# A change to a kernel

A Trainium2 kernel in Tile for eight cores. Each change is traced through the code before it is run; then its result is given, and at the end why.

## The inputs

From the reference program:

~~~python
kernel_name = 'mk_vit_tower_postln_d1_tok_img512_r4_fbab72'
~~~

The reference program's inputs, by name, type and shape, before any split over the cores:

~~~text
x: bfloat16 [64, 84, 84, 3]
L0_tok_conv_w: bfloat16 [16, 16, 15, 128]
L0_tok_conv_b: bfloat16 [128]
L0_tok_gamma: bfloat16 [128]
L0_tok_beta: bfloat16 [128]
L0_tok_dense_w: bfloat16 [128, 128]
L0_tok_dense_b: bfloat16 [128]
L0_attn_K1_w: bfloat16 [128, 128]
L0_attn_K1_b: bfloat16 [128]
L0_attn_Q1_w: bfloat16 [128, 128]
L0_attn_K2_w: bfloat16 [128, 128]
L0_attn_K2_b: bfloat16 [128]
L0_attn_Q2_w: bfloat16 [128, 128]
L0_attn_V_w: bfloat16 [128, 128]
L0_attn_lambda_q1: bfloat16 [8, 1]
L0_attn_lambda_k1: bfloat16 [8, 1]
L0_attn_lambda_q2: bfloat16 [8, 1]
L0_attn_lambda_k2: bfloat16 [8, 1]
L0_attn_gn_w: bfloat16 [128]
L0_attn_gn_b: bfloat16 [128]
L0_attn_out_w: bfloat16 [128, 128]
L0_attn_out_b: bfloat16 [128]
L0_ffn_gfc1_w: bfloat16 [128, 128]
L0_ffn_gfc1_b: bfloat16 [128]
L0_ffn_gfc2_w: bfloat16 [8, 128]
L0_ffn_gfc2_b: bfloat16 [8]
L0_ffn_W1: bfloat16 [512, 128]
L0_ffn_b1: bfloat16 [512]
L0_ffn_W2: bfloat16 [128, 512]
L0_ffn_b2: bfloat16 [128]
L0_ffn_ln_g: bfloat16 [128]
L0_ffn_ln_b: bfloat16 [128]
L0_ffn_tv_W1: bfloat16 [8, 512, 128]
L0_ffn_tv_b1: bfloat16 [8, 512]
L0_ffn_tv_W2: bfloat16 [8, 128, 512]
L0_ffn_tv_b2: bfloat16 [8, 128]
L0_ffn_tv_ln_g: bfloat16 [8, 128]
L0_ffn_tv_ln_b: bfloat16 [8, 128]
~~~

## The kernel

This version passes the check below.

~~~python
import contextlib
import concourse.bass as bass
from concourse import mybir
from concourse.libnrt import PhysicalAddress
from concourse.replica_groups import logical_to_physical_core_id
from concourse.kernels.custom_comms.operand import get_peer_info
BF = mybir.dt.bfloat16
F32 = mybir.dt.float32
ACT = mybir.ActivationFunctionType
ALU = mybir.AluOpType
AX = mybir.AxisListType
def input_shard_spec():
    c8 = ("core_a", "core_b", "hbm")
    return {"x": (c8, None, None, None), "L0_ffn_tv_W1": (c8, None, None), "L0_ffn_tv_W2": (c8, None, None)}
def _t(h):
    return h[tuple(slice(None) for _ in h.shape)]
def _d(h, offset, dims):
    return bass.AP(_t(h).tensor, offset, [list(d) for d in dims])
def kernel(tc, ins, outs):
    nc = tc.nc
    I = lambda n: ins[n]
    out = outs[0]
    with tc.sbuf_pool(name="sb", bufs=1) as sb, tc.psum_pool(name="ps", bufs=1) as ps:
        ncnt = [0]
        def S(shape, dt, name):
            return sb.tile(shape, dt, name=name)
        def PB(bank, shape, dt, name):
            ncnt[0] += 1
            return ps.tile(shape, dt, name=f"{name}_{ncnt[0]}", offset=2048 * bank)
        def after(*ins):
            es = contextlib.ExitStack()
            for i in ins:
                es.enter_context(tc.issue_after(i.ins))
            return es
        nc.scalar.preload_act_table_set("natural_log_exp_and_others")
        xt = S([40, 5 + 18 * 252], BF, "xt")
        onesq = S([128, 512], BF, "onesq")
        nc.vector.memset(onesq[:], 1.0)
        nc.vector.memset(xt[0:8, 0:257], 0.0)
        wc = S([128, 2, 5, 384], BF, "wc")
        nc.sync.dma_start(out=xt[8:40, 2:4541], in_=_d(I("x"), 15 * 252 - 3, [[4032, 4], [21168, 8], [1, 4539]]))
        nc.sync.dma_start(out=xt[0:8, 257:4541], in_=_d(I("x"), 0, [[21168, 8], [1, 4284]]))
        wb = S([96, 5, 384], BF, "wb")
        for h in range(2):
            nc.sync.dma_start(
                out=wc[:, h, :, :],
                in_=_d(I("L0_tok_conv_w"), h * 128 * 1920, [[1920, 128], [1, 1920]]),
            )
        nc.sync.dma_start(out=wb[:], in_=_d(I("L0_tok_conv_w"), 5 * 16 * 1920, [[1920, 96], [1, 1920]]))
        xq = S([40, 18, 54], BF, "xq")
        SL = {2: 0, 3: 1, 4: 2, 0: 3}
        xqc = S([40, 4, 976], BF, "xqc")
        nc.vector.memset(xqc[:, :, 972:976], 0.0)
        wrm = PB(7, [128, 512], F32, "wrm")
        for i in range(7):
            nc.tensor.matmul(wrm[:], onesq[:, 0:128], onesq[:], start=True, stop=True)
        nc.tensor.matmul(wrm[:, 0:320], onesq[:, 0:128], onesq[:, 0:320], start=True, stop=True)
        ident = S([128, 128], BF, "ident")
        nc.gpsimd.memset(ident[:], 1.0)
        nc.gpsimd.affine_select(out=ident[:], in_=ident[:], compare_op=ALU.is_equal, fill=0.0, base=0,
                                pattern=[[-1, 128]], channel_multiplier=1)
        PBASE = 56
        pm = S([128, 336], BF, "pm")
        nc.vector.memset(pm[:], 0.0)
        nc.vector.tensor_copy(
            pm[:, PBASE:PBASE + 144].rearrange("p (a b) -> p a b", a=8)[:, :, 0:16],
            ident[:].rearrange("p (a b) -> p a b", a=8),
        )
        zt = S([128, 8, 32], BF, "zt")
        qt = S([128, 2, 8, 32], BF, "qt")
        vbd = S([128, 8, 2, 4, 16], BF, "vbd")
        nc.vector.memset(zt[:], 0.0)
        nc.vector.memset(qt[:], 0.0)
        nc.vector.memset(vbd[:], 0.0)
        zer = S([128, 128], BF, "zer")
        nc.vector.memset(zer[:], 0.0)
        cbc = S([128, 1], BF, "cbc")
        nc.gpsimd.dma_start(out=cbc[:], in_=_d(I("L0_tok_conv_b"), 0, [[1, 128], [1, 1]]))
        vec = S([8, 128], BF, "vec")
        for i, n in enumerate(["L0_tok_dense_b", "L0_attn_out_b", "L0_tok_conv_b", "L0_tok_gamma", "L0_tok_beta",
                               "L0_attn_gn_w", "L0_attn_gn_b", "L0_ffn_gfc1_b"]):
            nc.gpsimd.dma_start(out=vec[i:i + 1, :], in_=_d(I(n), 0, [[128, 1], [1, 128]]))
        wn = S([128, 8, 128], BF, "wn")
        wnames = ["L0_attn_Q1_w", "L0_attn_Q2_w", "L0_attn_K1_w", "L0_attn_K2_w", "L0_attn_V_w", "L0_attn_out_w", "L0_ffn_gfc1_w"]
        dw = S([128, 128], BF, "dw")
        nc.sync.dma_start(out=dw[:], in_=_t(I("L0_tok_dense_w")))
        for i, n in enumerate(wnames):
            nc.sync.dma_start(out=wn[:, i, :], in_=_t(I(n)))
        nc.sync.dma_start(out=wn[0:8, 7, :], in_=_t(I("L0_ffn_gfc2_w")))
        w1n = S([128, 2, 4, 128], BF, "w1n")
        w2n = S([128, 2, 512], BF, "w2n")
        nc.sync.dma_start(out=w1n[:, 0, :, :], in_=_d(I("L0_ffn_tv_W1"), 0, [[512, 128], [1, 512]]))
        nc.sync.dma_start(out=w2n[:, 0, :], in_=_d(I("L0_ffn_tv_W2"), 0, [[512, 128], [1, 512]]))
        nc.sync.dma_start(out=w1n[:, 1, :, :], in_=_d(I("L0_ffn_W1"), 0, [[512, 128], [1, 512]]))
        nc.sync.dma_start(out=w2n[:, 1, :], in_=_t(I("L0_ffn_W2")))
        cen = S([128, 128], BF, "cen")
        nc.gpsimd.tensor_scalar_add(cen[:], ident[:], -1.0 / 128.0)
        lamr = S([1, 4, 8], BF, "lamr")
        for i, n in enumerate(["L0_attn_lambda_q1", "L0_attn_lambda_q2", "L0_attn_lambda_k1", "L0_attn_lambda_k2"]):
            nc.gpsimd.dma_start(out=lamr[:, i, :], in_=_d(I(n), 0, [[8, 1], [1, 8]]))
        gb2c = S([8, 1], BF, "gb2c")
        gb2r = S([1, 8], BF, "gb2r")
        nc.gpsimd.dma_start(out=gb2r[:], in_=_d(I("L0_ffn_gfc2_b"), 0, [[8, 1], [1, 8]]))
        nc.gpsimd.dma_start(out=gb2c[:], in_=_d(I("L0_ffn_gfc2_b"), 0, [[1, 8], [1, 1]]))
        lmul = S([1, 2, 8], F32, "lmul")
        nc.gpsimd.tensor_mul(lmul[:], lamr[:, 0:2, :], lamr[:, 2:4, :])
        sel = S([16, 4, 128], BF, "sel")
        nc.gpsimd.memset(sel[:], 0.0)
        nc.gpsimd.tensor_scalar_mul(sel[:].rearrange("r g (a k) -> r g a k", a=4)[:, :, :, 0:25],
                                    bass.AP(ident[:].tensor, 0, [[ident[:].ap[0][0], 16], [1, 4], [4, 4], [0, 25]]), -1.0)
        tvb1 = S([128, 512], BF, "tvb1")
        tvb2 = S([9, 128], BF, "tvb2")
        tvb2c = S([128, 128], BF, "tvb2c")
        lnt = S([9, 2, 128], BF, "lnt")
        nc.sync.dma_start(out=tvb2[0:8, :], in_=_t(I("L0_ffn_tv_b2")))
        nc.sync.dma_start(out=tvb2[8:9, :], in_=_d(I("L0_ffn_b2"), 0, [[128, 1], [1, 128]]))
        for i, (a, b) in enumerate([("L0_ffn_tv_ln_g", "L0_ffn_ln_g"), ("L0_ffn_tv_ln_b", "L0_ffn_ln_b")]):
            nc.sync.dma_start(out=lnt[0:8, i, :], in_=_t(I(a)))
            nc.sync.dma_start(out=lnt[8:9, i, :], in_=_d(I(b), 0, [[128, 1], [1, 128]]))
        mrow = S([1, 2, 8, 2, 8], BF, "mrow")
        hones = S([128, 64], BF, "hones")
        gmat = S([128, 128], BF, "gmat")
        gx = S([128, 25, 8], BF, "gx")
        coef = S([9, 2, 128], BF, "coef")
        onef = S([1, 128], F32, "onef")
        xb = xt[:].ap[0][0]
        nc.vector.tensor_copy(xq[:], bass.AP(xt[:].tensor, 2 + 48, [[xb, 40], [252, 18], [1, 54]]))
        for j in (0, 3, 4, 2):
            d_ = xqc[:, SL[j], 0:972].rearrange("p (c r x) -> p c r x", c=3, r=18)
            s_ = bass.AP(xt[:].tensor, 2 + 48 * j, [[xb, 40], [1, 3], [252, 18], [3, 18]])
            if j == 0:
                nc.vector.tensor_copy(d_, s_)
                dv_p = nc.vector.memset(d_[:, :, :, 0:1], 0.0)
            elif j == 2:
                with after(dv_p):
                    nc.vector.tensor_copy(d_[:, 0:2], bass.AP(s_.tensor, s_.offset, [[xb, 40], [1, 2], [252, 18], [3, 18]]))
                nc.scalar.activation(d_[:, 2], bass.AP(s_.tensor, s_.offset + 2, [[xb, 40], [252, 18], [3, 18]]), ACT.Copy)
            else:
                nc.scalar.activation(d_, s_, ACT.Copy)
        nc.vector.memset(tvb1[:], 0.0)
        nc.vector.memset(tvb2c[:], 0.0)
        cst = S([128, 128], BF, "cst")
        nc.vector.memset(cst[:], 0.0)
        nc.sync.dma_start(out=tvb1[0:8, :], in_=_t(I("L0_ffn_tv_b1")))
        nc.sync.dma_start(out=tvb1[8:9, :], in_=_d(I("L0_ffn_b1"), 0, [[512, 1], [1, 512]]))
        R0, GR = [-1, 10, 6], [7, 7, 4]
        xka = S([128, 5, 200], BF, "xka")
        xkb = S([128, 4, 200], BF, "xkb")
        xp = PB(0, [128, 2, 1024], BF, "xp")
        def xtr(j, t):
            g, c = divmod(t, 3)
            r, n = R0[g] + 1, GR[g]
            m = 18 * n
            if j == 1:
                src = bass.AP(xq[:].tensor, r * 54 + c, [[xq[:].ap[0][0], 40], [3, m]])
            else:
                m = 128
                k = c * 324 + r * 18
                src = xqc[:, SL[j], k:k + 128]
            bk, tt = (0, t) if t < 5 else (1, t - 5)
            return nc.tensor.transpose(xp[0:m, bk, tt * 200 + j * 40:tt * 200 + j * 40 + 40], src, ident[0:40, 0:40])
        SH = [(0, 0), (0, -1), (0, 1), (-1, 0), (1, 0)]
        fp = [PB(4 + g, [128, 384], F32, "fp") for g in range(3)]
        we = [S([128, 384], BF, f"we{g}") for g in range(3)]
        M = [128, 128, 72]
        P0 = [0, 8, 5]
        WS = [wc[:, 0], wc[:, 1], wb[:]]
        pe_x = []
        def fold(g, i0, i1):
            k = 96 if g == 2 else 128
            for i in range(i0, i1):
                a, b = SH[i]
                off = PBASE + (R0[g] - P0[g] - a) * 18 - 1 - b
                pe_x[:] = [nc.tensor.matmul(fp[g][0:M[g], :], pm[0:k, off:off + M[g]], WS[g][:, i, :], start=(i == 0), stop=(i == 4))]
        for j in (1, 3, 0, 4, 2):
            with after(*pe_x):
                for t in range(9):
                    x_ = xtr(j, t)
            pe_x[:] = [x_]
        dv_xk = nc.vector.tensor_copy(xka[0:126, 0:5, :], xp[0:126, 0, 0:1000].rearrange("p (t c) -> p t c", t=5))
        nc.scalar.activation(xkb[0:126, 0:1, :], xp[0:126, 1, 0:200].rearrange("p (t c) -> p t c", t=1), ACT.Copy)
        nc.scalar.activation(xkb[0:72, 1:4, :], xp[0:72, 1, 200:800].rearrange("p (t c) -> p t c", t=3), ACT.Copy)
        with after(dv_xk):
            nc.vector.memset(mrow[:], 0.0)
            mv_ = mrow[:].rearrange("p m a b c -> p m (a b c)").rearrange("p m (a t d) -> p m a t d", a=4, t=2)
            for m in range(2):
                nc.vector.memset(mv_[:, m, :, m, :], 1.0)
            nc.vector.memset(hones[:], 0.0)
            for a in range(4):
                nc.vector.memset(hones[32 * a:32 * a + 25, 16 * a:16 * a + 16], 1.0)
            nc.vector.memset(gmat[:], 0.0)
            for g in range(4):
                nc.vector.memset(gmat[32 * g:32 * g + 32, 32 * g:32 * g + 32], 1.0)
        for g in range(3):
            with after(*pe_x):
                fold(g, 0, 5)
            if g == 1:
                dv_w1 = nc.vector.tensor_copy(we[g][0:M[g]], fp[g][0:M[g]])
            else:
                nc.scalar.activation(we[g][0:M[g]], fp[g][0:M[g]], ACT.Copy)
        with after(dv_w1):
            nc.vector.memset(gx[:], 1.0)
            for i, (ce, cb) in enumerate([(0.030029296875, 0.76171875), (0.03 - 0.030029296875, 0.76 - 0.76171875)]):
                nc.vector.memset(coef[:, i], ce)
            nc.vector.memset(onef[:], 1.0)
            at0 = S([128, 2, 2, 4, 32], BF, "at0")
            nc.vector.memset(at0[:], 0.0)
        pq = []
        def P(f, *a, **k):
            with after(*pq):
                pq[:] = [f(*a, **k)]
            return pq[0]
        MM, TR = nc.tensor.matmul, nc.tensor.transpose
        cp = PB(3, [128, 512], F32, "cp")
        yp = PB(7, [128, 200], F32, "yp")
        wp = PB(2, [128, 8, 128], BF, "wp")
        wpk = PB(1, [128, 2, 128], BF, "wpk")
        wqk = S([128, 2, 8, 2, 16], BF, "wqk")
        def wqk_copy(u):
            nc.vector.tensor_copy(wqk[:, u].rearrange("p h m d -> p m h d"), (wp, wpk)[u][:, 0:2, :].rearrange("p m (h d) -> p m h d", h=8))
        for t in range(9):
            g, c = divmod(t, 3)
            K = 18 * GR[g]
            xk = xka[0:K, t, :] if t < 5 else xkb[0:K, t - 5, :]
            P(MM, yp[:], we[g][0:K, c * 128:c * 128 + 128], xk, start=(t == 0), stop=(t == 8))
            if t == 5:
                for i in range(2):
                    P(TR, wp[:, i, :], wn[:, i, :], ident[:])
                wqk_copy(0)
        yb = S([128, 8, 25], BF, "yb")
        ypv = yp[:].rearrange("p (j i b) -> p b i j", j=5, i=5)
        ybv = yb[:].rearrange("p b (i j) -> p b i j", i=5)
        dv_y = nc.vector.tensor_add(ybv, ypv, bass.AP(cbc[:].tensor, 0, [[cbc[:].ap[0][0], 128], [0, 8], [0, 5], [0, 5]]))
        P(MM, cp[:, 272:280], vec[:], ident[0:8, 0:8], start=True, stop=True)
        colb = S([128, 8], BF, "colb")
        ac_c = nc.scalar.activation(colb[:], cp[:, 272:280], ACT.Copy)
        cf = S([128, 8], F32, "cf")
        with after(dv_y):
            dv_z = nc.vector.tensor_copy(cf[:], cp[:, 272:280])
        for i in range(2):
            P(TR, wpk[:, i, :], wn[:, 2 + i, :], ident[:])
        dwp = PB(0, [128, 128], BF, "dwp")
        P(TR, dwp[:], dw[:], ident[:])
        with after(dv_z):
            wqk_copy(1)
        dwT = S([128, 128], BF, "dwT")
        with after(ac_c):
            ac_c = nc.scalar.activation(dwT[:], dwp[:], ACT.Copy)
        yc = PB(4, [128, 200], F32, "yc")
        P(MM, yc[:], cen[:], yb[:].rearrange("p b s -> p (b s)"), start=True, stop=True)
        P(MM, cp[:, 290:291], dw[:], colb[:, 4:5], start=True, stop=True)
        zb = S([128, 1], F32, "zb")
        nc.vector.tensor_add(zb[:], cp[:, 290:291], cf[:, 0:1])
        zbb = S([128, 1], BF, "zbb")
        dq = [nc.vector.tensor_copy(zbb[:], zb[:])]
        aq = []
        def D(f, *a, **k):
            with after(*dq):
                dq[:] = [f(*a, **k)]
            return dq[0]
        def A(*a, **k):
            with after(*aq):
                aq[:] = [nc.scalar.activation(*a, **k)]
            return aq[0]
        sq = S([128, 200], BF, "sq")
        with after(ac_c):
            A(sq[:], yc[:], ACT.Square)
        wcp = PB(1, [128, 512], F32, "wcp")
        P(MM, wcp[:], dwT[:], wqk[:].rearrange("p u h m d -> p (u h m d)"), start=True, stop=True)
        wcq = S([128, 2, 2, 128], BF, "wcq")
        for u in range(2):
            D(nc.vector.tensor_scalar_mul, wcq[:, u].rearrange("p g d -> p (g d)"), wcp[:, 256 * u:256 * u + 256], cf[:, 3:4])
        vp = PB(5, [128, 200], F32, "vp")
        P(MM, vp[:], onesq[:, 0:128], sq[:], start=True, stop=True)
        wd = S([128, 128], BF, "wd")
        A(wd[:], dw[:], ACT.Copy, scale=cf[:, 3:4])
        rs1 = S([128, 200], F32, "rs1")
        A(rs1[:], vp[:], ACT.Ln, bias=1e-3, scale=1.0 / 128.0)
        w_ = wqk[:].rearrange("p u h m d -> p (u h m d)")
        for g in range(2):
            P(MM, cp[:, 284 + g:285 + g], w_[:, g * 128:g * 128 + 128], zbb[:], start=True, stop=True)
        for m in range(2):
            P(MM, cp[:, 286 + m:287 + m], mrow[:, m].rearrange("p a b c -> p (a b c)"), onesq[0:1, 0:1], start=True, stop=True)
        HS = [slice(0, 100), slice(100, 200)]
        yn = S([128, 200], BF, "yn")
        for T in (1, 0):
            A(rs1[:, HS[T]], rs1[:, HS[T]], ACT.Exp, scale=-0.5)
            D(nc.vector.tensor_mul, yn[:, HS[T]], yc[:, HS[T]], rs1[:, HS[T]])
        qkc = S([128, 4], F32, "qkc")
        D(nc.vector.tensor_copy, qkc[:], cp[:, 284:288])
        for i in (4, 5):
            P(TR, wp[:, i, :], wn[:, i, :], ident[:])
        wrest = S([128, 392], BF, "wrest")
        A(wrest[:, 0:256], wp[:, 4:6, :].rearrange("p i d -> p (i d)"), ACT.Copy)
        wv, wo, wg1, wg2 = wrest[:, 0:128], wrest[:, 128:256], wrest[:, 256:384], wrest[:, 384:392]
        for i, (ce, cb) in enumerate([(0.030029296875, 0.76171875), (0.03 - 0.030029296875, 0.76 - 0.76171875)]):
            nc.gpsimd.affine_select(out=coef[:, i], in_=coef[:, i], compare_op=ALU.is_ge, fill=cb, base=7,
                                    pattern=[[0, 128]], channel_multiplier=-1)
        wown = S([128, 8, 128], BF, "wown")
        wbase = S([128, 8, 128], BF, "wbase")
        wall = S([128, 8, 8, 128], BF, "wall")
        def fw_transpose(u, w, bank):
            tw = PB(bank, [128, 4, 128], F32 if w else BF, "tw")
            for ft in range(4):
                if w == 0:
                    P(TR, tw[:, ft, :], w1n[:, u, ft, :], ident[:])
                else:
                    P(MM, tw[:, ft, :], w2n[:, u, :].rearrange("p (f t) -> p t f", t=4)[:, ft, :], cen[:], start=True, stop=True)
            return tw
        for h in range(2):
            tw = PB(6 + h, [128, 2, 128], BF, "tw")
            for i in range(2):
                P(TR, tw[:, i, :], w1n[:, 0, 2 * h + i, :], ident[:])
            if h:
                D(nc.vector.tensor_copy, wown[:, 2:4], tw[:])
            else:
                A(wown[:, 0:2], tw[:], ACT.Copy)
        q0 = PB(2, [128, 2, 200], F32, "q0")
        qk = {1: [PB(g, [128, 2, 100], F32, "qk1")[:] for g in range(2)],
              0: [t.rearrange("p (u s) -> p u s", u=2) for t in (cp[:, 0:200], q0[:, 0, :])]}
        for T in (1, 0):
            for g in range(2):
                for u in range(2):
                    P(MM, qk[T][g][:, u, :], wcq[:, u, g, :], yn[:, HS[T]], start=True, stop=True)
        zp = q0[:, 1, :]
        P(MM, zp, wd[:], yn[:], start=True, stop=True)
        def q_evac(T, g):
            o_, i_ = qt[:, g, 4 * T:4 * T + 4, 0:25], qk[T][g][:, 0, :].rearrange("p (b s) -> p b s", b=4)
            if g == 0:
                D(nc.vector.tensor_add, o_, i_, bass.AP(qkc[:].tensor, 0, [[qkc[:].ap[0][0], 128], [0, 4], [0, 25]]))
            else:
                A(o_, i_, ACT.Identity, bias=qkc[:, 1:2])
        kbd = [S([128, 2, 200], BF, f"kbd{g}") for g in range(2)]
        def k_evac_v(T, g, m, n):
            k_, q_ = qk[T][g][:, 1, :], qkc[:]
            D(nc.vector.tensor_mul, kbd[g][:, m:m + n, HS[T]],
              bass.AP(k_.tensor, k_.offset, [[k_.ap[0][0], 128], [0, n], [1, 100]]),
              bass.AP(q_.tensor, 2 + m, [[q_.ap[0][0], 128], [1, n], [0, 100]]))
        def k_evac_a(T, g, m):
            A(kbd[g][:, m, HS[T]], qk[T][g][:, 1, :], ACT.Copy, scale=qkc[:, 2 + m:3 + m])
        q_evac(1, 0)
        k_evac_v(1, 0, 0, 2)
        q_evac(1, 1)
        k_evac_a(1, 1, 0)
        k_evac_a(1, 1, 1)
        k_evac_v(0, 1, 1, 1)
        q_evac(0, 0)
        k_evac_v(0, 0, 0, 2)
        A(zt[:, :, 0:25], zp.rearrange("p (b s) -> p b s", b=8), ACT.Identity, bias=zb[:, 0:1])
        q_evac(0, 1)
        k_evac_a(0, 1, 0)
        sp = [PB(4 + 2 * h, [128, 2, 512], F32, "sp") for h in range(2)]
        def scores(T, a0, a1):
            for i4 in range(4):
                b = T * 4 + i4
                for hg in range(2):
                    for a in range(a0, a1):
                        o_ = sp[a // 2][32 * i4:32 * i4 + 32, a % 2, T * 100 + hg * 50:T * 100 + hg * 50 + 50]
                        P(MM, o_, qt[32 * a:32 * a + 32, hg, b, :], kbd[hg][32 * a:32 * a + 32, :, b * 25:b * 25 + 25],
                          start=True, stop=True, tile_position=(32 * a, 32 * i4))
        st1 = PB(0, [128, 4, 4, 25], F32, "st1")
        def scores_t(hg):
            for m in range(2):
                for i4 in range(4):
                    b = 4 + i4
                    for a in range(4):
                        e = slice(32 * a, 32 * a + 32)
                        P(MM, st1[32 * a:32 * a + 25, hg * 2 + m, i4, :], kbd[hg][e, m, b * 25:b * 25 + 25],
                          qt[e, hg, b, 0:25], start=False, stop=False, tile_position=(32 * a, 32 * a))
        c2 = S([128, 1], BF, "c2")
        sv = [[t[:, :, T * 100:T * 100 + 100].rearrange("p a (g k) -> p a g k", k=25) for t in sp] for T in range(2)]
        mx0 = S([128, 4, 4, 1], F32, "mx0")
        mx1 = S([128, 16], BF, "mx1")
        mx1v = mx1[:].rearrange("p (a g) -> p a g", a=4)
        mxT = S([16, 128], BF, "mxT")
        e0 = S([128, 4, 4, 25], F32, "e0")
        att = [S([128, 2, 2, 4, 32], BF, "att0"), S([128, 2, 2, 4, 25], BF, "att1")]
        AH = [slice(0, 2), slice(2, 4)]
        scores(1, 0, 4)
        P(MM, st1[:].rearrange("p g i q -> p (g i q)"), zer[:], onesq[:, 0:400], start=True, stop=False)
        for h in range(2):
            D(nc.vector.tensor_reduce, out=mx1v[:, AH[h]], in_=sv[1][h], op=ALU.max, axis=AX.X)
        lexp = S([1, 2, 8], F32, "lexp")
        A(lexp[:], lmul[:], ACT.Exp)
        vps = PB(1, [128, 8, 2, 16], F32, "vps")
        for b in range(8):
            for a in range(4):
                P(MM, vps[32 * a:32 * a + 32, b], zt[:, b, :], wv.rearrange("p (g a d) -> p a g d", g=2, a=4)[:, a], start=True, stop=True)
        for a in range(4):
            e = slice(32 * a, 32 * a + 32)
            A(vbd[e, :, :, a, :], vps[e], ACT.Copy)
        scores(0, 0, 2)
        D(nc.vector.tensor_reduce, out=mx0[:, 0:2, :, 0], in_=sv[0][0], op=ALU.max, axis=AX.X)
        scores(0, 2, 4)
        D(nc.vector.tensor_reduce, out=mx0[:, 2:4, :, 0], in_=sv[0][1], op=ALU.max, axis=AX.X)
        mt = cp[0:16, 320:448]
        P(MM, mt, mx1[:], ident[:], start=True, stop=True)
        D(nc.vector.tensor_copy, mxT[:], mt)
        scores_t(0)
        scores_t(1)
        at0v = at0[:, :, :, :, 0:25].rearrange("p g m a k -> p a (g m) k")
        for h, t in zip(AH, sv[0]):
            D(nc.vector.tensor_sub, e0[:, h], t, mx0[:, h].to_broadcast([128, 2, 4, 25]))
            A(at0v[:, h], e0[:, h], ACT.Exp, scale=0.25)
        for g4 in range(4):
            P(MM, st1[:, g4], sel[:, g4, :], mxT[:].rearrange("p (i q) -> p i q", i=4)[:, :, 0:25], start=False, stop=(g4 == 3))
        A(att[1][:].rearrange("p g m i q -> p (g m i q)"), st1[:].rearrange("p g i q -> p (g i q)"), ACT.Exp, scale=0.25)
        tw = PB(2, [128, 2, 128], F32, "tw")
        for i in range(2):
            P(MM, tw[:, i, :], w2n[:, 0, :].rearrange("p (f t) -> p t f", t=4)[:, i, :], cen[:], start=True, stop=True)
        A(wown[:, 4:6], tw[:], ACT.Copy)
        lneg = S([1, 8, 1], F32, "lneg")
        nc.gpsimd.tensor_sub(lneg[:, :, 0], lexp[:, 1, :], lexp[:, 0, :])
        nc.gpsimd.tensor_scalar_add(lneg[:], lneg[:], -0.2)
        l16 = S([1, 8, 16], F32, "l16")
        po_l = nc.gpsimd.tensor_copy(l16[:], lneg[:].to_broadcast([1, 8, 16]))
        P(MM, cp[:, 316:317], wo, colb[:, 6:7], start=True, stop=True)
        D(nc.vector.scalar_tensor_tensor, c2[:], cp[:, 316:317], cf[:, 1:2], zb[:], op0=ALU.add, op1=ALU.add)
        att0v = att[0][:].rearrange("p g m i q -> p (g m) (i q)")
        for h in range(2):
            tp = PB(6 + h, [128, 2, 128], BF, "tp")
            for q in range(2):
                P(TR, tp[:, q, :], at0[:].rearrange("p g m a k -> p (g m) (a k)")[:, 2 * h + q, :], ident[:])
            D(nc.vector.tensor_copy, att0v[:, 2 * h:2 * h + 2], tp[:])
        gb2f = S([8, 1], F32, "gb2f")
        nc.gpsimd.tensor_copy(gb2f[:], gb2c[:])
        tvm = S([9, 2], F32, "tvm")
        D(nc.vector.tensor_reduce, out=tvm[:, 0:1], in_=tvb2[:], op=ALU.add, axis=AX.X)
        nc.gpsimd.tensor_scalar_mul(tvm[:, 1:2], tvm[:, 0:1], 1.0 / 128.0)
        nc.gpsimd.tensor_scalar_sub(tvb2c[0:9], tvb2[:], tvm[:, 1:2])
        o = S([128, 8, 25], F32, "o")
        st = S([128, 2, 8], BF, "st")
        ops = {}
        for T in (1, 0):
            atv = att[T][:]
            op = PB([5, 4][T], [128, 2, 2, 4, 32], F32, f"op{T}")
            ops[T] = op
            for hg in range(2):
                h = slice(64 * hg, 64 * hg + 64)
                if True:
                    P(MM, op[h, 1, :, :, 0:25], hones[:], atv[:, hg, :, :, 0:25], start=True, stop=True)
            for hg in range(2):
                h = slice(64 * hg, 64 * hg + 64)
                for i4 in range(4):
                    pe_o = P(MM, op[h, 0, :, i4, 0:25], vbd[:, T * 4 + i4, hg].rearrange("p a d -> p (a d)"),
                                            atv[:, hg, :, i4, 0:25], start=True, stop=True)
        P(MM, cp[:, 313:314], l16[:].rearrange("p a b -> p (a b)"), onef[:, 0:1], start=True, stop=True)
        P(MM, cp[:, 305:313], onesq[0:1, 0:128], gb2r[:], start=True, stop=True)
        tw = PB(0, [128, 2, 128], F32, "tw")
        for i in range(2):
            pe_o = P(MM, tw[:, i, :], w2n[:, 0, :].rearrange("p (f t) -> p t f", t=4)[:, 2 + i, :], cen[:], start=True, stop=True)
        with after(pe_o):
            nc.tensor.matmul(cp[0:1, 320:448], c2[:], cen[:], start=True, stop=True)
            nc.tensor.matmul(cp[:, 0:128], dwT[:], cen[:], start=True, stop=True)
            nc.tensor.matmul(cp[:, 128:256], wn[:, 5, :], cen[:], start=True, stop=True)
        with after(pe_o):
            wp2 = PB(2, [128, 136], BF, "wp2")
            nc.tensor.transpose(wp2[:, 0:128], wn[:, 6, :], ident[:])
            nc.tensor.transpose(wp2[:, 128:136], wn[0:8, 7, :], ident[0:8, 0:8])
            lp = PB(6, [128, 256], F32, "lp")
            for i in range(2):
                pe_lp = nc.tensor.matmul(lp[:], coef[:, i], lnt[:].rearrange("p a b -> p (a b)"), start=(i == 0), stop=(i == 1))
        lng = S([128, 2, 128], F32, "lng")
        lc = S([128, 9], F32, "lc")
        osq = S([128, 8, 25], F32, "osq")
        rS = [S([128, 2, 4, 25], F32, f"rS{T}") for T in range(2)]
        ow = [S([128, 2, 4, 25], F32, f"ow{T}") for T in range(2)]
        im = [slice(0, 4), slice(4, 8)]
        for T in (1, 0):
            A(rS[T][:], ops[T][:, 1, :, :, 0:25], ACT.Ln)
            A(rS[T][:], rS[T][:], ACT.Exp, scale=-1.0)
        A(wown[:, 6:8], tw[:], ACT.Copy)
        with tc.collective(replica_groups=[list(range(8))], shared_outs=[wall[:]], sems=1) as cc:
            (recv,) = cc.sems
            inc = cc.remote_dma_broadcast_einops(wall[:].rearrange("p e w d -> p e (w d)"), wown[:].rearrange("p w d -> p (w d)"),
                                                 remote_sem=recv, repeat="R p f -> S p R f")
            cc.wait_inc(recv, inc, acquire=[wall[:]])
        def owm(T):
            D(nc.vector.tensor_mul, ow[T][:], ops[T][:, 0, :, :, 0:25], rS[T][:])
        def odiff(T):
            D(nc.vector.scalar_tensor_tensor, o[:, im[T]], ow[T][:, 1], lc[:, 8:9], ow[T][:, 0], op0=ALU.mult, op1=ALU.add)
        def sums(k, T):
            with nc.allow_low_precision("matmul operand"):
                D(nc.vector.tensor_reduce, out=st[:, k, im[T]], in_=[o, osq][k][:, im[T]], op=ALU.add, axis=AX.X)
        wdC = S([128, 128], BF, "wdC")
        wosC = S([128, 128], BF, "wosC")
        A(wrest[:, 256:392], wp2[:], ACT.Copy)
        owm(1)
        D(nc.vector.tensor_copy, lc[:], cp[:, 305:314])
        odiff(1)
        A(osq[:, im[1]], o[:, im[1]], ACT.Square)
        owm(0)
        sums(0, 1)
        A(cst[0:1, :], cp[0:1, 320:448], ACT.Copy)
        odiff(0)
        A(osq[:, im[0]], o[:, im[0]], ACT.Square)
        sums(1, 1)
        A(wdC[:], cp[:, 0:128], ACT.Copy, scale=cf[:, 3:4])
        sums(0, 0)
        sums(1, 0)
        A(wosC[:], cp[:, 128:256], ACT.Copy, scale=cf[:, 5:6])
        A(lng[:].rearrange("p a b -> p (a b)"), lp[:], ACT.Copy)
        gp = PB(4, [128, 16, 1], F32, "gp")
        with after(pe_lp):
            twb = [fw_transpose(1, 0, 0)]
        pe_gp = P(nc.tensor.matmul, gp[:, :, 0], gmat[:], st[:].rearrange("p a b -> p (a b)"), start=True, stop=True)
        gv = S([128, 8], F32, "gv")
        nc.scalar.activation(gv[:], gp[:, 0:8, 0], ACT.Square, scale=1.0 / 800.0)
        nc.vector.scalar_tensor_tensor(gv[:], gp[:, 8:16, 0], 1.0 / 800.0, gv[:], op0=ALU.mult, op1=ALU.subtract)
        grs = S([128, 8, 1], F32, "grs")
        nc.scalar.activation(grs[:, :, 0], gv[:], ACT.Ln, bias=1e-5)
        ac_g = nc.scalar.activation(grs[:], grs[:], ACT.Exp, scale=-0.5)
        oc = S([128, 8, 25], F32, "oc")
        nc.vector.scalar_tensor_tensor(oc[:], gp[:, 0:8, :].to_broadcast([128, 8, 25]), -1.0 / 800.0, o[:], op0=ALU.mult, op1=ALU.add)
        on = S([128, 25, 8], BF, "on")
        nc.vector.tensor_mul(on[:].rearrange("p s b -> p b s"), oc[:], grs[:].to_broadcast([128, 8, 25]))
        with after(pe_gp):
            twb.append(fw_transpose(1, 1, 1))
        with after(ac_g):
            nc.scalar.activation(wbase[:, 0:4], twb[0][:], ACT.Copy)
        hx = S([128, 25, 8], BF, "hx")
        hxf = hx[:].rearrange("p s b -> p (s b)")
        def warm(n):
            w = PB(2, [128, 128], F32, "w")
            for _ in range(n):
                nc.tensor.matmul(w[:], onesq[:, 0:128], onesq[:, 0:128], start=True, stop=True)
        rp = PB(6, [128, 200], F32, "rp")
        nc.tensor.matmul(rp[:], cst[:], onesq[:, 0:200], start=True, stop=False)
        nc.tensor.matmul(rp[:], wdC[:], yn[:].rearrange("p (b s) -> p s b", b=8), start=False, stop=False)
        warm(2)
        pe_rp = nc.tensor.matmul(rp[:], wosC[:], on[:].rearrange("p s b -> p (s b)"), start=False, stop=True)
        s2 = S([128, 200], BF, "s2")
        ac_s2 = nc.scalar.activation(s2[:], rp[:], ACT.Square)
        with after(ac_s2):
            nc.scalar.activation(wbase[:, 4:8], twb[1][:], ACT.Copy)
        rb = S([128, 200], BF, "rb")
        nc.vector.tensor_copy(rb[:], rp[:])
        with after(pe_rp):
            warm(4)
        v2 = PB(5, [128, 200], F32, "v2")
        pe_v2 = nc.tensor.matmul(v2[:], onesq[:, 0:128], s2[:], start=True, stop=True)
        r2 = S([128, 25, 8], F32, "r2")
        r2f = r2[:].rearrange("p s b -> p (s b)")
        def hv(ap, T):
            return ap.rearrange("p (s b) -> p s b", b=8)[:, :, 4 * T:4 * T + 4]
        for T in range(2):
            nc.scalar.activation(hv(r2f, T), hv(v2[:], T), ACT.Ln, bias=1e-5, scale=1.0 / 128.0)
        for T in range(2):
            nc.scalar.activation(hv(r2f, T), hv(r2f, T), ACT.Exp, scale=-0.5)
        with after(pe_v2):
            warm(2)
        gh = PB(7, [128, 200], F32, "gh")
        pe_gh = nc.tensor.matmul(gh[:], wg1, rb[:], start=True, stop=True)
        ghm = S([128, 200], F32, "ghm")
        for T in range(2):
            dv_gm = nc.vector.tensor_mul(hv(ghm[:], T), hv(gh[:], T), hv(r2f, T))
        with after(dv_gm):
            nc.vector.tensor_mul(hxf, rp[:], r2f)
        G = S([128, 8, 8], BF, "G")
        xg = S([128, 8, 25, 8], BF, "xg")
        def gscale(dst, src, e0=0, e1=8):
            n = e1 - e0
            s_ = bass.AP(src.tensor, src.offset, [[src.ap[0][0], 128], [0, n], [8, 25], [1, 8]])
            g_ = bass.AP(G[:].tensor, 8 * e0, [[G[:].ap[0][0], 128], [8, n], [0, 25], [1, 8]])
            return nc.vector.tensor_mul(dst[:, e0:e1], s_, g_)
        ghr = S([128, 25, 8], F32, "ghr")
        ghrf = ghr[:].rearrange("p s b -> p (s b)")
        ghs = S([128, 8], F32, "ghs")
        for T in range(2):
            nc.scalar.activation(hv(ghrf, T), hv(ghm[:], T), ACT.Relu, bias=cf[:, 7:8])
            nc.vector.tensor_reduce(out=ghs[:, 4 * T:4 * T + 4], in_=hv(ghrf, T).rearrange("p s b -> p b s"), op=ALU.add, axis=AX.X)
        pr = S([128, 8, 8], BF, "pr")
        wg2b = bass.AP(wrest[:].tensor, 384, [[wrest[:].ap[0][0], 128], [1, 8], [0, 8]])
        ghsb = bass.AP(ghs[:].tensor, 0, [[ghs[:].ap[0][0], 128], [0, 8], [1, 8]])
        nc.vector.tensor_mul(pr[:], wg2b, ghsb)
        ghb = S([128, 8], BF, "ghb")
        nc.gpsimd.tensor_copy(ghb[:], ghs[:])
        gq = PB(6, [128, 64], F32, "gq")
        FB = [0, 5, 4, 1]
        pe_f = [None]
        fps = []
        with after(pe_gh):
            warm(12)
        for ft in range(4):
            fps.append(PB(FB[ft], [128, 200], F32, f"f1{ft}"))
            pe_fb = nc.tensor.matmul(fps[ft][:], wbase[:, ft, :], hxf, start=True, stop=False)
        with after(pe_fb):
            pe_gq = nc.tensor.matmul(gq[:, 0:64], onesq[:, 0:128], pr[:].rearrange("p e b -> p (e b)"), start=True, stop=True)
        gq2 = PB(7, [8, 8], F32, "gq2")
        with after(pe_gq):
            nc.tensor.matmul(gq2[:], wg2, ghb[:], start=True, stop=True)
        gb = bass.AP(lc[:].tensor, 0, [[lc[:].ap[0][0], 128], [1, 8], [0, 8]])
        nc.vector.scalar_tensor_tensor(G[:], gq[:, 0:64].rearrange("p (e b) -> p e b", e=8), 1.0 / 25.0, gb, op0=ALU.mult, op1=ALU.add)
        for e0, e1 in [(0, 1), (1, 3), (3, 8)]:
            dv_x = gscale(xg[:], hx[:], e0, e1)
        gqb = bass.AP(gq2[:].tensor, gq2[:].offset, [[gq2[:].ap[0][0], 8], [0, 25], [1, 8]])
        nc.scalar.activation(gx[0:8], gqb, ACT.Identity, bias=gb2f[:, 0:1], scale=1.0 / 25.0)
        gxf = gx[:].rearrange("p s b -> p (s b)")
        H = [(0, 128), (128, 200)]
        hl = [S([128, 128], F32, f"hl{u}") for u in range(2)]
        mine = [S([128, 128], BF, "mine0"), S([72, 128], BF, "mine1")]
        hr = S([128, 4, 200], BF, "hr")
        hg_ = [S([128, 8, 25, 8], BF, f"hg{ft}") for ft in range(4)]
        def f1e(ft, e0, e1):
            for e in range(e0, e1):
                pe_f[0] = nc.tensor.matmul(fps[ft][:], wall[:, e, ft, :], xg[:, e].rearrange("p s b -> p (s b)"), start=False, stop=(e == 7))
        def f1(ft, e0):
            f1e(ft, e0, 8)
            nc.scalar.activation(hr[:, ft, :], fps[ft][:], ACT.Relu)
            src = hr[:, ft, :]
            for e0 in ([0, 4] if ft == 3 else [0]):
                gscale(hg_[ft][:], src, e0, e0 + 4 if ft == 3 else 8)
        fo = [PB(2, [128, 128], F32, "fo0"), None]
        foT = PB(3, [128, 72], F32, "foT")
        def f2(u, ft):
            h = slice(*H[u])
            def mm(tok, w, **kw):
                if u == 0:
                    return nc.tensor.matmul(fo[0][:], tok, w, **kw)
                return nc.tensor.matmul(foT[:], w, tok, **kw)
            if ft < 0:
                mm(hxf[:, h], cen[:], start=True, stop=False)
                return
            mm(hr[:, ft, h], wbase[:, 4 + ft, :], start=False, stop=False)
            for e in range(8):
                if u == 0 and ft == 2 and e == 6:
                    nc.tensor.matmul(fo[1][:], rT[:], ident[:], start=True, stop=True)
                if ft == 3 and e == 0:
                    mm(gxf[:, h], tvb2c[:], start=False, stop=False)
                pe_f[0] = mm(hg_[ft][:, e].rearrange("p s b -> p (s b)")[:, h], wall[:, e, 4 + ft, :], start=False, stop=(ft == 3 and e == 7))
        with after(pe_gq):
            for u in (1, 0):
                f2(u, -1)
        with after(pe_gq):
            hqp = PB(6, [128, 2, 128], F32, "hqp")
            for u in range(2):
                n = H[u][1] - H[u][0]
                nc.tensor.matmul(hqp[0:n, u, :], hxf[:, slice(*H[u])], ident[:], start=True, stop=True)
        for u in range(2):
            n = H[u][1] - H[u][0]
            with after(dv_x):
                nc.vector.tensor_add(hl[u][0:n], hqp[0:n, u, :], lng[0:n, 1, :])
        fo[1] = PB(7, [72, 128], F32, "fo1")
        def f1b(ft):
            pe_f[0] = nc.tensor.matmul(fps[ft][:], tvb1[:].rearrange("p (f t) -> p t f", t=4)[:, ft, :], gxf, start=False, stop=False)
        f1e(0, 0, 1)
        f1e(1, 0, 1)
        with after(pe_f[0]):
            f1b(0)
            f1b(1)
        for ft in range(2):
            with after(pe_f[0]):
                f1e(ft, 1, 3)
        with after(pe_f[0]):
            f1b(2)
            f1b(3)
        for ft, e0 in [(0, 3), (1, 3), (2, 0), (3, 0)]:
            with after(pe_f[0]):
                f1(ft, e0)
        rT = S([128, 72], BF, "rT")
        for u, ft in [(1, 0), (0, 0), (1, 1), (0, 1), (1, 2), (1, 3)]:
            f2(u, ft)
        nc.scalar.activation(rT[:], foT[:], ACT.Copy)
        with after(pe_f[0]):
            f2(0, 2)
        f2(0, 3)
        def rstd(varap, name):
            r = S([varap.shape[0], 1], F32, name)
            nc.scalar.activation(r[:], varap, ACT.Ln, bias=1e-5)
            nc.scalar.activation(r[:], r[:], ACT.Exp, scale=-0.5)
            return r
        SP_ = [(0, 16), (16, 9)]
        N = [128, 72]
        r3 = [S([N[u], 1], F32, f"r3{u}") for u in range(2)]
        t1 = [S([N[u], 128], F32, f"t1{u}") for u in range(2)]
        t2 = [S([N[u], 128], F32, f"t2{u}") for u in range(2)]
        s6 = [S([N[u], 6], F32, f"s6{u}") for u in range(2)]
        mv = [S([N[u], 2], F32, f"mv{u}") for u in range(2)]
        last = []
        def dv(f, *a, **k):
            with after(*last):
                last[:] = [f(*a, **k)]
        def sq3(u):
            s3 = S([N[u], 128], F32, f"s3{u}")
            nc.scalar.activation(s3[:], fo[u][:], ACT.Square, accum_out=r3[u][:])
            nc.scalar.activation(r3[u][:], r3[u][:], ACT.Ln, bias=1e-5, scale=1.0 / 128.0)
            nc.scalar.activation(r3[u][:], r3[u][:], ACT.Exp, scale=-0.5)
        def gain(u):
            dv(nc.vector.tensor_mul, t1[u][:], fo[u][:], lng[0:N[u], 0, :])
        def resid(u):
            dv(nc.vector.scalar_tensor_tensor, t2[u][:], t1[u][:], r3[u][:, 0:1], hl[u][0:N[u]], op0=ALU.mult, op1=ALU.add)
        def bn(u):
            dv(nc.vector.bn_stats, s6[u][:], t2[u][:])
        def aggr(u):
            dv(nc.vector.bn_aggr, mv[u][:], s6[u][:])
        def fin(u):
            r = rstd(mv[u][:, 1:2], f"r4{u}")
            dv(nc.vector.tensor_scalar, mine[u][:], t2[u][:], mv[u][:, 0:1], r[:, 0:1], op0=ALU.subtract, op1=ALU.mult)
        sq3(1)
        gain(1)
        resid(1)
        sq3(0)
        for f, u in [(gain, 0), (bn, 1), (resid, 0), (aggr, 1), (bn, 0), (aggr, 0), (fin, 1), (fin, 0)]:
            f(u)
        for u in (1, 0):
            s0, n = SP_[u]
            [nc.scalar, nc.sync][u].dma_start(out=_d(out, s0 * 128, [[128, n], [3200, 8], [1, 128]]), in_=mine[u][:])
        land = tc.dram_tile([1600, 128], BF, name="land")
        ld = land[:]
        rest = [bass.AP(ld.tensor, ld.offset + 25600 + s0 * 128, [[3200, 56], [1, n * 128]]) for s0, n in SP_]
        with tc.collective(replica_groups=[list(range(8))], shared_outs=[ld], sems=2) as cc:
            for arm in tc.SwitchCoreId([mybir.EngineType.Pool, mybir.EngineType.SP], n=256):
                rank = arm.logical % 8
                base = arm.logical - rank
                addr = [PhysicalAddress.from_phys(logical_to_physical_core_id(base + r, arm.node_id_4), arm.node_id_4) for r in range(8)]
                to = get_peer_info(arm.pa, addr[0])
                for u in (1, 0):
                    s0, n = SP_[u]
                    if rank:
                        dst = bass.AP(ld.tensor, ld.offset + rank * 25600 + s0 * 128, [[128, n], [3200, 8], [1, 128]])
                        cc.remote_dma(dst, mine[u][:], remote_sem=cc.sems[u], pid=to.peer_pid,
                                      routing_id=to.peer_routing_id, dma_engine_mask=to.peer_dma_mask)
                if rank == 0:
                    cc.wait_entry_barrier(synchronizes=[ld])
                    inc = sum(get_peer_info(p, addr[0]).peer_dma_mask.bit_count() for p in addr[1:])
                    for u in (1, 0):
                        s0, n = SP_[u]
                        cc.wait_inc(cc.sems[u], inc, acquire=[rest[u]])
                        nc.sync.dma_start(out=_d(out, 25600 + s0 * 128, [[3200, 56], [1, n * 128]]), in_=rest[u])
~~~

## The check

Each version is built for the chip and then run in the instruction-level simulator with its race detector on. The run must end, and the outputs must be finite and agree with the reference within bounds. A version can fail by a data race, a semaphore race, a deadlock, NaN or inf, wrong values, a read of memory that it has not written, or a refusal by the build. The simulator fills memory that was never written with NaN and refuses most reads of bytes that still belong to an earlier tile. Tile gives a tile its slot at its first write; tiles of one tag take their slots in the order in which the code first writes them, while other ready work may be reordered; a deadlock over slots is found when the kernel is built. The race detector takes semaphore waits and drains, with what follows from them, as order. Queue order serves between TensorE's matmuls and transposes, except in the row-tile case below; on another engine it does not order a compute instruction's write after an earlier compute instruction's read, whatever the distance. It also counts as data races, when nothing orders them, two engines on one PSUM bank and 32-partition quadrant, reads included; two matmuls from different row tiles of one tiling mode into one bank and quadrant; and two Pool instructions in which different Q7 cores both read or both write the same 16 partitions, the cores being counted from each operand's start partition. A wait on an engine's compute instruction covers its earlier compute instructions. Most reads of SBUF or PSUM bytes last written under another tensor's name are refused, padding included.

## Change 1, to the kernel above

~~~diff
--- before.py
+++ after.py
@@ -416,6 +416,10 @@
         po_l = nc.gpsimd.tensor_copy(l16[:], lneg[:].to_broadcast([1, 8, 16]))
         P(MM, cp[:, 316:317], wo, colb[:, 6:7], start=True, stop=True)
         D(nc.vector.scalar_tensor_tensor, c2[:], cp[:, 316:317], cf[:, 1:2], zb[:], op0=ALU.add, op1=ALU.add)
+        P(MM, cp[:, 313:314], l16[:].rearrange("p a b -> p (a b)"), onef[:, 0:1], start=True, stop=True)
+        P(MM, cp[:, 305:313], onesq[0:1, 0:128], gb2r[:], start=True, stop=True)
+        lc = S([128, 9], F32, "lc")
+        D(nc.vector.tensor_copy, lc[:], cp[:, 305:314])
         att0v = att[0][:].rearrange("p g m i q -> p (g m) (i q)")
         for h in range(2):
             tp = PB(6 + h, [128, 2, 128], BF, "tp")
@@ -444,24 +448,9 @@
                 for i4 in range(4):
                     pe_o = P(MM, op[h, 0, :, i4, 0:25], vbd[:, T * 4 + i4, hg].rearrange("p a d -> p (a d)"),
                                             atv[:, hg, :, i4, 0:25], start=True, stop=True)
-        P(MM, cp[:, 313:314], l16[:].rearrange("p a b -> p (a b)"), onef[:, 0:1], start=True, stop=True)
-        P(MM, cp[:, 305:313], onesq[0:1, 0:128], gb2r[:], start=True, stop=True)
         tw = PB(0, [128, 2, 128], F32, "tw")
         for i in range(2):
             pe_o = P(MM, tw[:, i, :], w2n[:, 0, :].rearrange("p (f t) -> p t f", t=4)[:, 2 + i, :], cen[:], start=True, stop=True)
-        with after(pe_o):
-            nc.tensor.matmul(cp[0:1, 320:448], c2[:], cen[:], start=True, stop=True)
-            nc.tensor.matmul(cp[:, 0:128], dwT[:], cen[:], start=True, stop=True)
-            nc.tensor.matmul(cp[:, 128:256], wn[:, 5, :], cen[:], start=True, stop=True)
-        with after(pe_o):
-            wp2 = PB(2, [128, 136], BF, "wp2")
-            nc.tensor.transpose(wp2[:, 0:128], wn[:, 6, :], ident[:])
-            nc.tensor.transpose(wp2[:, 128:136], wn[0:8, 7, :], ident[0:8, 0:8])
-            lp = PB(6, [128, 256], F32, "lp")
-            for i in range(2):
-                pe_lp = nc.tensor.matmul(lp[:], coef[:, i], lnt[:].rearrange("p a b -> p (a b)"), start=(i == 0), stop=(i == 1))
-        lng = S([128, 2, 128], F32, "lng")
-        lc = S([128, 9], F32, "lc")
         osq = S([128, 8, 25], F32, "osq")
         rS = [S([128, 2, 4, 25], F32, f"rS{T}") for T in range(2)]
         ow = [S([128, 2, 4, 25], F32, f"ow{T}") for T in range(2)]
@@ -484,40 +473,49 @@
                 D(nc.vector.tensor_reduce, out=st[:, k, im[T]], in_=[o, osq][k][:, im[T]], op=ALU.add, axis=AX.X)
         wdC = S([128, 128], BF, "wdC")
         wosC = S([128, 128], BF, "wosC")
+        owm(1)
+        with after(pe_o):
+            nc.tensor.matmul(cp[0:1, 320:448], c2[:], cen[:], start=True, stop=True)
+            nc.tensor.matmul(cp[:, 0:128], dwT[:], cen[:], start=True, stop=True)
+            nc.tensor.matmul(cp[:, 128:256], wn[:, 5, :], cen[:], start=True, stop=True)
+        with after(pe_o):
+            wp2 = PB(2, [128, 136], BF, "wp2")
+            nc.tensor.transpose(wp2[:, 0:128], wn[:, 6, :], ident[:])
+            nc.tensor.transpose(wp2[:, 128:136], wn[0:8, 7, :], ident[0:8, 0:8])
+            lp = PB(6, [128, 256], F32, "lp")
+            for i in range(2):
+                pe_lp = nc.tensor.matmul(lp[:], coef[:, i], lnt[:].rearrange("p a b -> p (a b)"), start=(i == 0), stop=(i == 1))
+        lng = S([128, 2, 128], F32, "lng")
         A(wrest[:, 256:392], wp2[:], ACT.Copy)
-        owm(1)
-        D(nc.vector.tensor_copy, lc[:], cp[:, 305:314])
         odiff(1)
         A(osq[:, im[1]], o[:, im[1]], ACT.Square)
         owm(0)
         sums(0, 1)
-        A(cst[0:1, :], cp[0:1, 320:448], ACT.Copy)
         odiff(0)
         A(osq[:, im[0]], o[:, im[0]], ACT.Square)
         sums(1, 1)
+        A(cst[0:1, :], cp[0:1, 320:448], ACT.Copy)
         A(wdC[:], cp[:, 0:128], ACT.Copy, scale=cf[:, 3:4])
         sums(0, 0)
         sums(1, 0)
         A(wosC[:], cp[:, 128:256], ACT.Copy, scale=cf[:, 5:6])
-        A(lng[:].rearrange("p a b -> p (a b)"), lp[:], ACT.Copy)
         gp = PB(4, [128, 16, 1], F32, "gp")
         with after(pe_lp):
             twb = [fw_transpose(1, 0, 0)]
         pe_gp = P(nc.tensor.matmul, gp[:, :, 0], gmat[:], st[:].rearrange("p a b -> p (a b)"), start=True, stop=True)
         gv = S([128, 8], F32, "gv")
-        nc.scalar.activation(gv[:], gp[:, 0:8, 0], ACT.Square, scale=1.0 / 800.0)
+        A(gv[:], gp[:, 0:8, 0], ACT.Square, scale=1.0 / 800.0)
         nc.vector.scalar_tensor_tensor(gv[:], gp[:, 8:16, 0], 1.0 / 800.0, gv[:], op0=ALU.mult, op1=ALU.subtract)
         grs = S([128, 8, 1], F32, "grs")
-        nc.scalar.activation(grs[:, :, 0], gv[:], ACT.Ln, bias=1e-5)
-        ac_g = nc.scalar.activation(grs[:], grs[:], ACT.Exp, scale=-0.5)
+        A(grs[:, :, 0], gv[:], ACT.Ln, bias=1e-5)
+        ac_g = A(grs[:], grs[:], ACT.Exp, scale=-0.5)
         oc = S([128, 8, 25], F32, "oc")
         nc.vector.scalar_tensor_tensor(oc[:], gp[:, 0:8, :].to_broadcast([128, 8, 25]), -1.0 / 800.0, o[:], op0=ALU.mult, op1=ALU.add)
         on = S([128, 25, 8], BF, "on")
         nc.vector.tensor_mul(on[:].rearrange("p s b -> p b s"), oc[:], grs[:].to_broadcast([128, 8, 25]))
         with after(pe_gp):
             twb.append(fw_transpose(1, 1, 1))
-        with after(ac_g):
-            nc.scalar.activation(wbase[:, 0:4], twb[0][:], ACT.Copy)
+        A(wbase[:, 0:4], twb[0][:], ACT.Copy)
         hx = S([128, 25, 8], BF, "hx")
         hxf = hx[:].rearrange("p s b -> p (s b)")
         def warm(n):
@@ -530,7 +528,8 @@
         warm(2)
         pe_rp = nc.tensor.matmul(rp[:], wosC[:], on[:].rearrange("p s b -> p (s b)"), start=False, stop=True)
         s2 = S([128, 200], BF, "s2")
-        ac_s2 = nc.scalar.activation(s2[:], rp[:], ACT.Square)
+        ac_s2 = A(s2[:], rp[:], ACT.Square)
+        A(lng[:].rearrange("p a b -> p (a b)"), lp[:], ACT.Copy)
         with after(ac_s2):
             nc.scalar.activation(wbase[:, 4:8], twb[1][:], ACT.Copy)
         rb = S([128, 200], BF, "rb")
@@ -580,7 +579,7 @@
         pe_f = [None]
         fps = []
         with after(pe_gh):
-            warm(12)
+            warm(8)
         for ft in range(4):
             fps.append(PB(FB[ft], [128, 200], F32, f"f1{ft}"))
             pe_fb = nc.tensor.matmul(fps[ft][:], wbase[:, ft, :], hxf, start=True, stop=False)
~~~

### Trace

1. The hunks, in order.
 - Hunk 1: the two matmuls into `cp[:, 313:314]` and `cp[:, 305:313]` (bank 3), the tile `lc` and its copy from `cp[:, 305:314]` move up behind the `c2` op.
 - Hunk 2: those two matmuls leave their old place, and the `after(pe_o)` groups (`cp` 320:448, 0:128, 128:256; `wp2` in bank 2; `lp` in bank 6) and the tile `lng` leave too.
 - Hunk 3: those groups return behind `owm(1)`; the `cst` copy moves later; the copy of `lp` into `lng` leaves; `gv`, `grs` and `wbase[:, 0:4]` join the `A` chain.
 - Hunk 4: the square of `rp` into `s2` joins the `A` chain, and the copy of `lp` into `lng` is placed after it.
 - Hunk 5: `warm(12)` becomes `warm(8)`.

2. Hunk 1: does each operand have a writer? `l16` is written by `po_l`, in the line above the new matmuls. `onef` is set to 1.0 under `after(dv_w1)`, `gb2r` is loaded by an early DMA, and `onesq` is set first of all. Columns 305 to 312 and 313 are both written by the moved matmuls before `lc` reads 305:314. `lc` keeps its shape [128, 9], and its later uses, `lc[:, 8:9]` in `odiff` and the AP `gb`, follow the copy in the code. The operands close.

3. Hunk 1 and bank 3: can the matmuls meet a reader in the same bank and quadrant? The earlier reader on VectorE is the `c2` op on `cp[:, 316:317]`, and before it the `mxT` copy of `cp[0:16, 320:448]`. All are accesses of the one tile `cp`. Tile's tracker serializes two engines on one bank within a tensor, so the matmul waits for the `c2` read and the `lc` copy waits for the matmul. The groups are single matmuls with `start=True` and `stop=True`, so a cleared bit has no open sum to spoil. This closes.

4. Hunk 1 and chain order: does `P` or `D` now wait on something later? The `P` matmul of `l16` waits for GpSimd, which waits for `lexp`, written by an `A` exp much earlier. The `D` chain then waits for `lc` before the `tp` copies. None of these needs a later instruction, so no cycle starts here.

5. Hunks 2 and 3: is `pe_o` still set, and do the banks free up? `pe_o` is now the second `tw` matmul in bank 0, as in the old place. `wp2` takes bank 2, whose last tile, the `tw` read into `wown[:, 4:6]`, was read earlier on the `A` chain. `lp` takes bank 6, last held by `tp` for h = 0, copied out by a `D` copy before the `op` matmuls. `owm(1)` reads only `ops[1]` and `rS[1]`. The copy of `wp2` into `wrest[:, 256:392]` follows its two transposes in the code. These first writes close.

6. Hunk 3, the `cst`, `wdC`, `wosC` copies: they read `cp` after the three matmuls in the code, and `cst` is consumed by the first `rp` matmul, further down. `gv` is now behind `wosC` on the `A` chain; `gp` needs `st`, hence the `osq` squares, which are earlier on that chain. `grs` needs the VectorE `gv` update, which needs only `gp` and `gv`. `wbase[:, 0:4]` needs `twb[0]`, four transposes in bank 0, whose earlier `tw` was copied into `wown[:, 6:8]` before. No wait points forward here.

7. Hunk 4: which tile holds bank 6 between the write of `lp` and its new read? The lines in code order are `lp = PB(6, [128, 256], F32, "lp")` with its two matmuls, then `rp = PB(6, [128, 200], F32, "rp")` with `nc.tensor.matmul(rp[:], cst[:], onesq[:, 0:200], start=True, stop=False)`, then `ac_s2 = A(s2[:], rp[:], ACT.Square)`, then `A(lng[:].rearrange("p a b -> p (a b)"), lp[:], ACT.Copy)`. `PB` places a tile at `offset=2048 * bank`, so both start at byte 12288 of the partition. `lp` holds 256 × 4 = 1024 bytes and `rp` 800; PSUM tiles are padded to a bank of 2048 bytes. They overlap fully. Before the change the read of `lp` stood ahead of `gp` and therefore ahead of the first write of `rp`.

8. What does the first write of `rp` wait for? A tile gets its slot at its first write, and the slot of `lp` returns only at its release, which depends on all of its accessors. The accessors of `lp` are the two matmuls and the `lng` copy. So the first `rp` matmul needs the `lng` copy to have been issued and finished.

9. Can the `lng` copy come first? The helper `A` runs each activation under `after(*aq)`, and `aq` holds the one before, here `ac_s2`. The copy thus carries an edge from the `s2` square on the same engine. The square reads `rp`, and needs `pe_rp`, the third `rp` matmul, which follows the first. The circle is: first `rp` matmul needs the release of `lp`; the release needs the `lng` copy; the copy needs the square; the square needs `rp` written. Reordering of ready work cannot break it, since no member of the circle is ever ready.

10. Could the names alone free the slot? `rp` and `lp` have different names (`PB` gets none for reuse and appends a counter), but the fixed offset puts them on the same bytes. If the two were let through together, the `lng` copy would read bytes last written as `rp`, a refused read; the allocation rule stops the build before any such run.

11. Hunk 5: `warm(8)` only issues fewer matmuls into a private tile in bank 2 that nothing reads, and `fo[0]` takes that bank later with its own `start=True`. Values are not touched.

12. Weighing: hunks 1, 2, 3 and 5 close. Hunk 4 sets a cycle over bank 6 that is present in every schedule and does not depend on timing. It is met at the scheduling of the kernel, ahead of any simulated race or value. The forecast is a deadlock over slots, found at the build. What remains is the chance that a tile with a fixed offset is treated otherwise, in which case the stale read of `lp` would be next.

Verdict before the run: it deadlocks (chance of passing: 3 in 100).

### Result

The version deadlocked.

~~~text
concourse.bass_interp.DeadlockException: Deadlock detected!
Tile rp_34_727 (needed by I-728, InstMatmult from kernel.py::526) is waiting for a slot of tag 'offset=12288 bytes=2048 bufs=1 align_bytes=32' of pool 'ps' (bufs=1); all of that tag's slots are held by lp_30_686.
If the tiles on a line above must be live at the same time, raise bufs= for their tag or give some of them another tag.
If tiles on the same bytes must be live at the same time, give one of them other bytes, for example with offset= or a larger ring window.
Core 0, ins I-729, InstMatmult from kernel.py::527 deadlocked waiting for instruction I-728, InstMatmult from kernel.py::526 to start in instruction I-729
Core 0, ins I-733, InstMatmult from kernel.py::529 deadlocked waiting for instruction I-729, InstMatmult from kernel.py::527 to start in instruction I-733
Core 0, ins I-735, InstActivation from kernel.py::263 deadlocked waiting for instruction I-733, InstMatmult from kernel.py::529 to complete in instruction I-735
Core 0, ins I-736, InstActivation from kernel.py::263 deadlocked waiting for instruction I-735, InstActivation from kernel.py::263 to start in instruction I-736
Core 0, ins I-737, InstActivation from kernel.py::534 deadlocked waiting for instruction I-735, InstActivation from kernel.py::263 to start in instruction I-737
Core 0, ins I-739, InstTensorCopy from kernel.py::536 deadlocked waiting for instruction I-735, InstActivation from kernel.py::263 to complete in instruction I-739
Core 0, ins I-741, InstMatmult from kernel.py::524 deadlocked waiting for instruction I-733, InstMatmult from kernel.py::529 to start in instruction I-741
Core 0, ins I-742, InstMatmult from kernel.py::524 deadlocked waiting for instruction I-741, InstMatmult from kernel.py::524 to start in instruction I-742
Core 0, ins I-742, InstMatmult from kernel.py::524 deadlocked waiting for instruction I-733, InstMatmult from kernel.py::529 to start in instruction I-742
[cut]
~~~

## Trying a fix

Steps 7 to 9 found this circle: I-728 is the first `rp` matmul, `rp_34_727` needs offset 12288 (bank 6), and `lp_30_686` holds it. A repair can free `rp` from `lp`; bank 7 is idle until `gh`, so the late `lng` copy can stay.

~~~diff
--- before.py
+++ after.py
@@ -483,5 +483,5 @@
             nc.tensor.transpose(wp2[:, 0:128], wn[:, 6, :], ident[:])
             nc.tensor.transpose(wp2[:, 128:136], wn[0:8, 7, :], ident[0:8, 0:8])
-            lp = PB(6, [128, 256], F32, "lp")
+            lp = PB(7, [128, 256], F32, "lp")
             for i in range(2):
                 pe_lp = nc.tensor.matmul(lp[:], coef[:, i], lnt[:].rearrange("p a b -> p (a b)"), start=(i == 0), stop=(i == 1))
~~~

In bank 7 `lp` waits only for the second `tp`, copied out by `D` earlier. `rp` then waits for the first `tp`. The new dependence is `gh` on the `lng` copy, which follows `ac_s2`; that square needs `rp`, never `gh`, so no circle returns. `lp` keeps 1024 bytes in one bank. The moved `lc` copy and the longer `A` chain could still hide a second fault, but both were followed without finding one. Chance of passing: 90 in 100.

The patched version passed the check.

The run confirms that with `lp` in bank 7 the kernel builds and agrees with the reference; the patched version was not run on a chip. The patch cures the fault and keeps every hunk, the late `lng` copy included. It gives up one freedom: the first write of `gh` must now wait for that copy. Moving the copy ahead of the first `rp` matmul would also mend it. No run tested a hunk alone.

## Why change 1 failed

The deciding rule is Tile's: a tile placed by offset may be first written only after the last use of the tile written earlier on its bytes, and a copy traced later counts as such a use.

Before the change the `lng` copy was traced ahead of `gp`, behind the `wosC` copy on the `A` chain. Nothing it waited for needed `rp`, so the slot could come free.

On a chip. The build stops while the instructions are being ordered, so no program exists and nothing reaches a chip.

The trace in hindsight. Step 9 decided it, on steps 7 and 8. Step 2 misplaces `po_l`: it is not in the line above the new matmuls, since the matmul into `cp[:, 316:317]` and the `c2` op stand between. `l16` is still written before they read it, so the verdict does not change.

The recounted numbers hold: 6 × 2048 = 12288, 256 × 4 = 1024 and 200 × 4 = 800.

Step 10 held that the differing names do not free the slot, and the tag in the message, made of the offset, bears it out. The doubt left in step 12, that a fixed offset is treated otherwise, is settled the same way. The trace named no second fault, and the patched version showed none.

To carry over. When a change moves the last use of a tile placed by offset later, find each tile first written after it on any of its bytes and check that the moved use does not depend, through data, slots or a helper's chain such as `A`, on an instruction that needs that next tile.
